# A change to a kernel

A Trainium2 kernel in raw Bass. Each change is traced through the code before it is run; then its result is given, and at the end why.

## The inputs

From the reference program:

~~~python
kernel_name = 'mk_sandwich_d2_jaxref_r8_a6d8a6'
~~~

The reference program's inputs, by name, type and shape:

~~~text
L0_attn_x: float32 [2, 512, 512]
L0_attn_wq: float32 [512, 512]
L0_attn_wk: float32 [512, 512]
L0_attn_wv: float32 [512, 512]
L0_attn_wo: float32 [512, 512]
L0_ffn_gate_w: float32 [1376, 512]
L0_ffn_up_w: float32 [1376, 512]
L0_ffn_down_w: float32 [512, 1376]
L0_ffn_gate_a: float32 [16, 512]
L0_ffn_gate_b: float32 [1376, 16]
L0_ffn_up_a: float32 [16, 512]
L0_ffn_up_b: float32 [1376, 16]
L0_ffn_down_a: float32 [16, 1376]
L0_ffn_down_b: float32 [512, 16]
L1_attn_Win: float32 [64, 512]
L1_attn_bin: float32 [64]
L1_attn_ln1_w: float32 [4, 64]
L1_attn_ln1_b: float32 [4, 64]
L1_attn_phz_re: float32 [4, 64]
L1_attn_phz_im: float32 [4, 64]
L1_attn_lc_re: float32 [4, 64]
L1_attn_lc_im: float32 [4, 64]
L1_attn_sc_lin: float32 [4, 64]
L1_attn_ln2_w: float32 [4, 64]
L1_attn_ln2_b: float32 [4, 64]
L1_attn_W1: float32 [4, 256, 64]
L1_attn_b1: float32 [4, 256]
L1_attn_W2: float32 [4, 64, 256]
L1_attn_b2: float32 [4, 64]
L1_attn_lnl_w: float32 [64]
L1_attn_lnl_b: float32 [64]
L1_attn_Wout: float32 [512, 64]
L1_attn_bout: float32 [512]
L1_ffn_w1: int32 [5504, 64]
L1_ffn_s1: float32 [11008]
L1_ffn_w2: int32 [5504, 64]
L1_ffn_s2: float32 [11008]
L1_ffn_w3: int32 [5504, 64]
L1_ffn_s3: float32 [11008]
~~~

## The kernel

This version passes the check below. Parts that the changes do not touch are left out, as marked.

~~~python
from collections import defaultdict
from contextlib import ExitStack
import concourse.bass as bass
from concourse import mybir
F32 = mybir.dt.float32
F32R = mybir.dt.float32r
BF16 = mybir.dt.bfloat16
I32 = mybir.dt.int32
ALU = mybir.AluOpType
ACT = mybir.ActivationFunctionType
AX_X = mybir.AxisListType.X
P = 128
B, S, D = 2, 512, 512
N = B * S
NT = N // P
TB = S // P
KD = D // P
H, HD = 32, 16
NPAIR = H // 2
F = 1376
HT = [(k * P, min(P, F - k * P)) for k in range((F + P - 1) // P)]
GROUPS = [(0, 4), (4, 8), (8, 11)]
RING = 5
STAGED = 6
CHUNKS = ((0, 4, 1, 5), (2, 6, 3, 7))
ORD = CHUNKS[0] + CHUNKS[1]
PROBS = 6
RANK = 16
GROUP4 = 64
C = 64
DEPTH, DFF = 4, 256
EPS = 1e-5
HALF = S // 2
TURN_LOW, TURN_HIGH = 32, 16
def sandwich(nc, a, out):
    es = ExitStack()
    sems = {}
    def sem(name):
        if name not in sems:
            sems[name] = es.enter_context(nc.semaphore(name))
        return sems[name]
    def sb(ctx, name, shape, dt=F32):
        return ctx.enter_context(nc.sbuf_tensor(name, shape, dt))
    with es:
        psum = es.enter_context(nc.psum_tensor("psum", [P, 8, 512], F32))
        bank = [psum[:, i, :] for i in range(8)]
        PAIRS = [(b, p) for b in range(B) for p in range(NPAIR)]
        x = sb(es, "x", [P, NT, D])
        xt_hi = sb(es, "xt_hi", [P, KD, N], F32R)
        xt_lo = sb(es, "xt_lo", [P, KD, N], F32R)
        with ExitStack() as first_q:
            sb(first_q, "beside_first_q", [P, 4, D])
            q_first = sb(first_q, "q_first", [P, 4, S], F32R)
        y = sb(es, "y", [P, NT, D])
        ident = sb(es, "ident", [P, P])
        ident16 = sb(es, "ident16", [P, 2, P], BF16)
        causal16 = sb(es, "causal16", [P, 2, P], BF16)
        neghalf = sb(es, "neghalf", [P, 4])
        bnst = sb(es, "bnst", [P, 6])
        mv = sb(es, "mv", [P, 8, NT, 2])
        ve = sb(es, "ve", [P, 8, NT])
        rstd = sb(es, "rstd", [P, 8, NT])
        xn = sb(es, "xn", [P, 2, D])
        shifts = sb(es, "shifts", [P, 5, 2], I32)
        low_rows = sb(es, "low_rows", [P, 3])
        at = ExitStack()
        with at:
            qk = sb(at, "qk", [P, 2, NT, D])
            v = sb(at, "v", [P, NT, H * (HD + 1) + 32 - (HD + 1)])
            w_hi = sb(at, "w_hi", [P, 3, KD, D], F32R)
            w_lo = sb(at, "w_lo", [P, 3, KD, D], F32R)
            rope_c = sb(at, "rope_c", [P, 2, TB, HD])
            rope_s = sb(at, "rope_s", [P, 2, TB, HD])
            negmax = sb(at, "negmax", [P, len(PAIRS), TB, 2])
            einv = sb(at, "einv", [P, len(PAIRS) // 2, TB, 4])
            with ExitStack() as sub:
                w_raw = sb(sub, "w_raw", [P, KD, D])
                rot_c = sb(sub, "rot_c", [P, 2, D])
                rot_s = sb(sub, "rot_s", [P, 2, D])
            with ExitStack() as first_k:
                sb(first_k, "beside_first_k", [P, 4, 2, S])
                k_first = sb(first_k, "k_first", [P, 4, S], F32R)
            with ExitStack() as sub:
                probs = sb(sub, "probs", [P, PROBS, 2, S])
                max_row = sb(sub, "max_row", [P, TB, P], F32R)
                ident_r = sb(sub, "ident_r", [P, P], F32R)
                with ExitStack() as early:
                    heads_t = sb(early, "heads_t", [P, 2, S])
                o_hi = sb(sub, "o_hi", [P, 2, KD, P], F32R)
                o_lo = sb(sub, "o_lo", [P, 2, KD, P], F32R)
        ff = ExitStack()
        with ff:
            chan = sb(ff, "chan", [P, 10, DEPTH])
            pw = sb(ff, "pw", [P, 8, DEPTH])
            low_turn = sb(ff, "low_turn", [P, 2, DEPTH, TURN_LOW])
            high_turn = sb(ff, "high_turn", [P, 2, DEPTH, TURN_HIGH + 1])
            turn_tmp = sb(ff, "turn_tmp", [P, 2, DEPTH, TURN_LOW // 2])
            carry = sb(ff, "carry", [P, 4, DEPTH])
            negmean, shift_x, off = (sb(ff, name, [P, NT]) for name in ("negmean", "shift_x", "off"))
            off_tmp = sb(ff, "off_tmp", [P, 3, NT])
            raw = sb(ff, "raw", [P, STAGED, D])
            wgu_hi = sb(ff, "wgu_hi", [P, 4, KD, P], F32R)
            wgu_lo = sb(ff, "wgu_lo", [P, 4, KD, P], F32R)
            lora_b = sb(ff, "lora_b", [P, F], F32R)
            lora_a_hi = sb(ff, "lora_a_hi", [P, KD, P], F32R)
            lora_a_lo = sb(ff, "lora_a_lo", [P, KD, P], F32R)
            lora_x = sb(ff, "lora_x", [P, 2, D], F32R)
            lora_x_hi = sb(ff, "lora_x_hi", [P, D], F32R)
            turns = sb(ff, "turns", [P, DEPTH, 2, HALF])
            wd_hi = sb(ff, "wd_hi", [P, RING, D], F32R)
            wd_lo = sb(ff, "wd_lo", [P, RING, D], F32R)
            h_hi = sb(ff, "h_hi", [P, RING, D], F32R)
            with ExitStack() as before:
                b_raw = sb(before, "b_raw", [P, F])
                b_hi = sb(before, "b_hi", [P, F], F32R)
                a_raw = sb(before, "a_raw", [P, KD, P])
            h_lo = sb(ff, "h_lo", [P, RING, D], F32R)
            sg = sb(ff, "sg", [P, 2, D])
            hf = sb(ff, "hf", [P, 2, D])
            with ExitStack() as first:
                side_d = sb(first, "side_d", [P, F + D], F32R)
                d_raw = sb(first, "d_raw", [P, F + D])
                d_hi = sb(first, "d_hi", [P, F + D], F32R)
            with ExitStack() as mx:
                g1 = sb(mx, "g1", [P, 2, B, HALF])
                ht, hb, hn, active, cos_in, sin_in, cos_out, sin_out = (
                    sb(mx, name, [P, HALF]) for name in ("ht", "hb", "hn", "active", "cos_in", "sin_in", "cos_out", "sin_out"))
                dscl = sb(mx, "dscl", [P, DEPTH, P])
                w1t = sb(mx, "w1t", [P, DEPTH, DFF])
                w2t = sb(mx, "w2t", [P, DEPTH, 2, C])
                wout = sb(mx, "wout", [P, D])
                bout = sb(mx, "bout", [P, D], F32R)
                one_rows = sb(mx, "one_rows", [P, P], F32R)
                win = sb(mx, "win", [P, KD, C])
                binb = sb(mx, "binb", [P, C])
                b2b = sb(mx, "b2b", [P, DEPTH, C])
                b1 = sb(mx, "b1", [P, DEPTH, 2])
                last = sb(mx, "last", [P, 2])
                mbn = sb(mx, "mbn", [P, 4, 6])
                mmv = sb(mx, "mmv", [P, 4, 2])
                var_eps = sb(mx, "var_eps", [P, 4])
                inv_dev = sb(mx, "inv_dev", [P, 4])
                less_mean = sb(mx, "less_mean", [P, 4])
                shift_h = sb(mx, "shift_h", [P, 4])
            with ExitStack() as mx:
                xt_mix = sb(mx, "xt_mix", [P, 2, KD, P])
            with ExitStack() as bias:
                sb(bias, "before_bias", [P, 1792])
                bout_raw = sb(bias, "bout_raw", [P, D])
                one_raw = sb(bias, "one_raw", [P, P])
            with ExitStack() as stage:
                sb(stage, "before_stage", [P, 6936])
                stage_w = sb(stage, "stage_w", [P, 2, D])
                stage_s = sb(stage, "stage_s", [P, 2, D])
        block = es.enter_context(nc.Block())
        ONE, TWO, TURN, FLIP, PV, PLACE, STACK, ALSO = range(8)
        FIRST_WO = [tau for tau in range(NT) if ORD[tau] < TB]
        THEN_WO = [tau for tau in range(NT) if ORD[tau] >= TB]
        NPR = len(PAIRS)
        NQ = NPR // 2
        PERIODS = []
        def first_wo(n, part):
            steps = (("o_turn", "o_hi", "o_lo"), ("wo",), ("y_wo",), ("y_stats", "y_rstd"), ("x_sum", "x_stats", "x_rstd"))[part]
            return [(ALSO, (what,) + (0,) * (part > 2) + (FIRST_WO[n],), 0) for what in steps]
        for m in range(-1, NQ + 1):
            now_a, now_b, next_a, next_b = range(2 * m, 2 * m + 4)
            ahead = m // 2 + 2 if m >= 0 and m % 2 == 0 else 0
            stack = m // 2 + 1 if m % 2 == 0 else 0
            todo = [(TURN, int(m < 0), 0), (TURN, int(m < 0), 1), (STACK, stack, 0), (TWO, now_a, 0), (ONE, next_a, 3), (PLACE, now_b, 0),
                    (TWO, now_a, 1), (ONE, next_a, 2), (PV, m - 1, 3), (TWO, now_b, 0), (TURN, ahead, 0), (ONE, next_a, 1),
                    (TWO, now_b, 1), (ONE, next_a, 0), (PV, m, 0), (TURN, ahead, 1),
                    (TWO, now_a, 2), (ONE, next_b, 3), (FLIP, m - 1, 0), (PV, m, 1), (TWO, now_b, 2), (ONE, next_b, 2), (PLACE, next_a, 0),
                    (TWO, now_a, 3), (ONE, next_b, 1), (PV, m, 2), (TWO, now_b, 3), (ONE, next_b, 0)]
            if m in (NQ - 4, NQ - 3):
                for c in range(2):
                    todo[8 + 10 * c:8 + 10 * c] = [(ALSO, ("w_hi", 1, 0, m - NQ + 4, c), 0), (ALSO, ("w_lo", 1, 0, m - NQ + 4, c), 0)]
            if m == NQ - 1:
                todo = [(TWO, now_a, 0), (PLACE, now_b, 0), (TWO, now_a, 1), *first_wo(0, 0), (PV, m - 1, 3), (TWO, now_b, 0), *first_wo(0, 1),
                        (TWO, now_b, 1), *first_wo(0, 2), *first_wo(1, 0), (PV, m, 0), (TWO, now_a, 2), (FLIP, m - 1, 0), *first_wo(1, 1),
                        (TWO, now_b, 2), *first_wo(1, 2), *first_wo(0, 3), (PV, m, 1), (TWO, now_a, 3), (PV, m, 2), (TWO, now_b, 3),
                        *first_wo(2, 0), *first_wo(0, 4)]
            if m == NQ:
                todo = [(PV, m - 1, 3), *first_wo(2, 1), (FLIP, m - 1, 0), *first_wo(2, 2), *first_wo(3, 0), *first_wo(1, 3), *first_wo(3, 1), *first_wo(3, 2)]
            PERIODS += [(what, p, i) for what, p, i in todo
                        if what == ALSO or (1 <= p < NPR // 4 if what in (TURN, STACK) else 0 <= p < (NQ if what in (FLIP, PV) else NPR))]
            if m == NQ - 2:
                three_pairs = sum(e[0] in (ONE, TWO, FLIP) for e in PERIODS)
        RINGED = [e for e in PERIODS if e[0] in (ONE, TWO, FLIP)]
        nth = {}
        for what in (ONE, TWO, FLIP):
            for n, e in enumerate([e for e in RINGED if e[0] == what]):
                nth[e] = n
        TWOS = [e for e in RINGED if e[0] == TWO]
        ring = {e: n % 3 if n < three_pairs else n % 2 for n, e in enumerate(RINGED)}
        EARLY = [("chan_in",), ("side_in", 0), ("side_in", 1)] + [("w_in", 1, 0, m, c) for m in range(STAGED // 3) for c in range(3)]
        EARLY += [e for what, e, _ in PERIODS if what == ALSO]
        def before_in_banks(e):
            n = RINGED.index(e)
            return next((RINGED[k] for k in range(n - 1, -1, -1) if ring[RINGED[k]] == ring[e]), None)
        def pair_of_banks(e):
            return psum[:, 2 * ring[e]:2 * ring[e] + 2, :]
        COMBOS = ((0, 0), (0, 1), (1, 0))
        ROPE_LAG = 3
        RAW = [w_raw[:, :, :], y[:, 0:KD, :], y[:, KD:2 * KD, :]]
        XT = (xt_hi, xt_lo)
        FIRST = 16
        slot_of = [n % 4 if n < FIRST else (n - FIRST) % PROBS for n in range(len(TWOS))]
        before_in_slot = [max((k for k in range(n) if slot_of[k] == slot_of[n]), default=None) for n in range(len(TWOS))]
        def probs_of(e):
            return probs[:, slot_of[nth[e]], :, :]
        def stacked(xt, g):
            if g < 4:
                return (q_first if xt is xt_hi else k_first)[:, g, :]
            return xt[:, 2 * (g // 4 % 2):2 * (g // 4 % 2) + 2, :].rearrange("p k n -> p (k n)")[:, g % 4 * S:(g % 4 + 1) * S]
        def q_stack(g):
            return stacked(xt_hi, g)
        def k_stack(g):
            return stacked(xt_lo, g)
        def turn_bank(g, i):
            return bank[6 + i if g == 1 else 6]
        def o_tile(tau, part):
            if tau in FIRST_WO:
                return XT[part][:, 0:2, :].rearrange("p k n -> p (k n)")[:, FIRST_WO.index(tau) * S:FIRST_WO.index(tau) * S + S].rearrange("p (k n) -> p k n", k=KD)
            return (o_hi, o_lo)[part][:, THEN_WO.index(tau) % 2, :, :]
        def o_bank(tau):
            return bank[4 if tau in FIRST_WO else 4 + THEN_WO.index(tau) % 2]
        def wo_bank(tau):
            return bank[5 if tau in FIRST_WO else THEN_WO.index(tau) % 2]
        def two_before(tau):
            n = THEN_WO.index(tau)
            return THEN_WO[n - 2] if n >= 2 else None
        def q_less_max(g):
            return w_hi[:, 1 + g % 4 // 2, 2 + g % 2, :]
        def turned_hi(G):
            return w_hi[:, 1 + G % 2, 0:2, :] if G else y[:, 0:2, :].bitcast(F32R)
        def turned_lo(G):
            return w_lo[:, 1 + G % 2, 0:2, :] if G else y[:, 2:4, :].bitcast(F32R)
        full13 = nc.dram_tensor("full13", (len(HT), 2, P, D), F32).ap()
        full2, merged_d = (nc.dram_tensor(name, (len(HT), P, D), F32).ap() for name in ("full2", "merged_d"))
        turned = nc.dram_tensor("turned", (2, 2, P, 4, S), F32).ap()
        PR, PI, LR, LI = 2, 3, 4, 5
        NM = len(HT)
        STEPS = [(s, ch, m) for s in (1, 3) for ch in range(2) for m in range(NM)]
        PRODUCTS = [(s, ch, m, g) for s, ch, m in STEPS for g in range(2)]
        TILES = [(s, ch, m, c) for s, ch, m in STEPS for c in range(3)]
        QUANT = [(m, c) for m in range(NM) for c in range(3)]
        GROUP_OF = [gq for gq, (m0, m1) in enumerate(GROUPS) for m in range(m0, m1)]
        def hid(m):
            return HT[m][1]
        def down_order(gq):
            ms = range(*GROUPS[gq])
            if gq < len(GROUPS) - 1:
                return [(j, m) for j in range(TB) for m in ms]
            return [(j, m) for j in range(2) for m in ms[:-1]] + [(j, ms[-1]) for j in range(2)] + [(j, m) for j in range(2, TB) for m in ms]
        def parts_of(s, part):
            items = [(k, i, j) for k in range(KD) for i, j in COMBOS] + ([None] if s == 1 else [])
            edge = (0, 5, 9, 13) if s == 1 else (0, 4, 8, 12)
            return items[edge[part]:edge[part + 1]]
        plan, todo = {}, {}
        def put(engine, us, *event, after=(), rank=1, lag=0.15):
            plan[event] = (engine, us, after, rank, lag)
        def xn_free(s, tau):
            if tau % TB >= 2 or s == 0:
                return ("xt", s, tau - 2)
            return ("xt", *((0, NT - 1), (2, TB - 1), (1, TB - 1), (1, NT - 1))[2 * s - 2 + tau // TB])
        def turned_tiles(s, ch):
            return [("xt_lo", s, TB * ch + j) for j in range(TB)]
        def xt_bank_free(s, tau):
            if s == 0:
                return [("xt_lo", 0, tau - 2)] if tau >= 2 else []
            if s == 2:
                return []
            if tau % TB >= 2:
                return [("xt_mix", 1, tau - 1)]
            return [("xt_lo", 2, j) for j in range(TB)] if tau >= TB else [("xt_lo", 0, NT - 2), ("merge", NM - 1), ("lora_x", 1)] if tau == 0 else [("xt_lo", 0, NT - 1)]
        def boundary(s, tau, ready):
            ch, rank = tau // TB, int(s < 2)
            put("DVE", 1.0, "y_stats", s, tau, after=(ready,), rank=rank)
            put("POOL", 0.9, "y_rstd", s, tau, after=(("y_stats", s, tau),), rank=0)
            put("DVE", 0.78 if s < 3 else 1.8, "x_sum", s, tau, after=(("y_rstd", s, tau),), rank=rank)
            if s < 3:
                put("DVE", 1.25, "x_stats", s, tau, after=(("x_sum", s, tau),), rank=rank)
                put("POOL", 1.3, "x_rstd", s, tau, after=(("x_stats", s, tau),), rank=0)
                put("ACT", 0.82, "xn", s, tau, after=(("x_rstd", s, tau), xn_free(s, tau), *([("wo", FIRST_WO[-1])] if s == 0 else [])))
                put("PE", 0.7, "xt", s, tau, after=(("xn", s, tau), *xt_bank_free(s, tau)), rank=0)
                if s == 1:
                    put("ACT", 0.65, "xt_mix", s, tau, after=(("xt", s, tau), ("win", tau - 2)), rank=0)
                    put("PE", 1.05, "win", tau, after=(("xt_mix", s, tau), ("merge", NM - 1), ("lora_x", 1), *([("h_zero", ch, 0)] if tau % TB == 2 else [])), rank=0)
                else:
                    put("ACT", 0.65, "xt_hi", s, tau, after=(("xt", s, tau),), rank=0)
                    put("DVE", 0.7, "xt_lo", s, tau, after=(("xt_hi", s, tau),), rank=rank)
            else:
                put("SP", 0.5, "out", tau, after=(("x_sum", s, tau),))
        def norm(ch, n, k):
            source = (("h_zero", ch, k) if n == 0 else ("h_conv", ch, n - 1, k) if n % 2 else ("h_mlp", ch, n - 1, k))
            put("DVE", 1.25, "h_stats", ch, n, k, after=(source,), rank=0)
            put("POOL", 1.15, "h_rstd", ch, n, k, after=(("h_stats", ch, n, k),), rank=0)
            put("ACT", 0.65, "h_norm", ch, n, k, after=(("h_rstd", ch, n, k),), rank=0)
            put("PE", 0.3, "h_turn", ch, n, k, after=(("h_norm", ch, n, k),), rank=0)
        def mixer(ch):
            for k in range(2):
                put("DVE", 0.3, "h_zero", ch, k, after=[("win", TB * ch + 2 * k + b) for b in range(B)] + [("mixer_in",), ("bout_lo",), ("turns", DEPTH - 1, 1)], rank=0)
            for l in range(DEPTH):
                n = 2 * l
                for k in range(2):
                    norm(ch, n, k)
                    put("ACT", 0.47, "active", ch, n, k, after=(("h_turn", ch, n, k),), rank=0)
                    put("DVE", 0.4, "cos_in", ch, n, k, after=(("active", ch, n, k), ("turns", l, 1)), rank=0)
                    put("POOL", 0.6, "sin_in", ch, n, k, after=(("active", ch, n, k), ("turns", l, 1)), rank=0)
                    before = [("cos_scan", ch, n, 0), ("sin_scan", ch, n, 0), ("carry", n - 2)] if k else [("carry", n)] if ch else [("decay",)]
                    put("DVE", 0.7, "cos_scan", ch, n, k, after=[("cos_in", ch, n, k)] + before, rank=0)
                    put("DVE", 0.7, "sin_scan", ch, n, k, after=(("sin_in", ch, n, k), ("cos_scan", ch, n, k)), rank=0)
# ... lines 313 to 316 left out
                if ch == 0:
                    put("DVE", 1.4, "carry", n, after=(("sin_out", ch, n, 1),), rank=1)
                for k in range(2):
                    norm(ch, n + 1, k)
# ... lines 321 to 326 left out
                    put("DVE", 0.28, "h_mlp", ch, n + 1, k, after=(("h_down", ch, n + 1, k), ("h_bias", ch, n + 1, k)), rank=0)
            n = 2 * DEPTH
            for k in range(2):
                norm(ch, n, k)
# ... lines 331 to 334 left out
        def up_bank_free(ch, n, k):
            return [("gate", ch, n, 0, 1)] if k else [("gate", ch, n - 2, 1, 1)] if n > 2 else [("h_zero", ch, 1)]
        def wout_bank_free(tau):
            return {1: [("gate", tau // TB, 2 * DEPTH - 1, 1, 1)], 3: [("xt_lo", 2, tau - 3)]}.get(tau % TB, [])
        last_main = [None]
        def main(us, *event, after=()):
            put("PE", us, *event, after=[*after, last_main[0]], rank=2, lag=0.0)
            last_main[0] = event
        def last_down(s, ch, m):
            gq = GROUP_OF[m]
            return ("down", s, ch, gq) + down_order(gq)[-1]
# ... lines 346 to 376 left out
        EVICT = ("part", "sum", "y_full")
# ... lines 378 to 397 left out
        def wo_product(n):
            tau = THEN_WO[n]
            main(2.9, "wo", tau, after=[("o_lo", tau)] + ([("y_wo", THEN_WO[n - 2])] if n >= 2 else []))
            put("ACT", 0.65, "y_wo", tau, after=(("wo", tau),), rank=0)
        def lora_tokens(ch):
            main(2.9, "lora_xa", ch, after=(("side_lo", 0), ("side_lo", 1), *turned_tiles(0, ch), ("merge", NM - 1 if ch else -1)))
            put("ACT", 0.65, "lora_xh", ch, after=(("lora_xa", ch),) + ((("gate_up", 1, 0, NM - 1, 1, 2),) if ch else ()), rank=0)
            put("DVE", 1.5, "lora_x", ch, after=(("lora_xh", ch),), rank=0)
        def ffn(s, ch):
            for m in range(NM):
                weights(s, ch, m)
                products(s, ch, m)
                for gq, (m0, m1) in enumerate(GROUPS):
                    if m == min(m1, NM - 1):
                        down(s, ch, gq)
            if s == 1 and ch == 0:
                lora_tokens(1)
            for j in range(TB):
                boundary(s, TB * ch + j, ("y_full", s, TB * ch + j))
# ... lines 417 to 442 left out
        for which, steps in (("p_low", 5), ("p_high", 4)):
            for k in range(steps):
                put("DVE", 1.4, which, k, after=((which, k - 1), ("p_abs",) if which == "p_low" else ("p_low", 4)), rank=3)
        for l in range(DEPTH):
            for k in range(2):
                put("DVE", 2.2, "turns", l, k, after=(("p_high", 3), ("side_lo", 2), ("wo", THEN_WO[-1]), ("turns", l, k - 1), ("full", 1, 0, 3 + l)), rank=3)
# ... lines 449 to 471 left out
        for nth_put, (e, (engine, us, deps, rank, lag)) in enumerate(plan.items()):
# ... lines 473 to 477 left out
        URGENT = {('boundary', 0, 0): 9, ('boundary', 1, 0): 387, ('boundary', 1, 1): -19, ('boundary', 2, 0): 48, ('boundary', 2, 1): 43, ('boundary', 3, 0): -31,
# ... lines 479 to 481 left out
        def part_of(what, *i):
# ... lines 483 to 494 left out
            if what in ("merged", "merge", "d_keep", "lora_xa", "lora_xh", "lora_x"):
                return "lora", 0, 0
            if what == "carry" or what[0:2] == "p_" or what in ("bout_hi", "bout_lo", "turns", "scales", "decay", "offsets", "out", "mixer_in") or not i or what[0:4] == "side" or what[-2:] == "wo" or what[0:2] == "o_":
                return "other", 0, 0
            return "mixer", i[0], 0
# ... lines 500 to 522 left out
        FLOW = EARLY + [e for e in FLOW if e not in EARLY]
# ... lines 524 to 529 left out
        def after(engine, e, *producer):
            assert order_of[producer] < order_of[e], (e, producer)
            engine.wait_ge(sem(producer[0]), counted[producer])
        def kept(engine, m, c):
            q = QUANT.index((m, c))
            engine.wait_ge(sem(f"quant_out{q % 2}"), 16 * (q // 2 + 1))
        def evicted(engine, e, gq, s, tau):
            after(engine, e, EVICT[gq], s, tau)
        def xt_bank(s, tau):
            return wout_bank(tau) if s == 2 else bank[(5, 7)[min(tau % TB, 1)] if s else 6 + tau % 2]
        def wout_bank(tau):
            return bank[(5, 6, 7, 5)[tau % TB]]
        def turn_cols(k):
            return bank[5 + 2 * k][:, 256 * k:256 * k + P]
        def back_cols(k):
            return bank[5 + 2 * k][:, 256 * k + P:256 * k + 2 * P]
        def up_cols(k, f):
            return slice(256 * (1 - k) + f * P, 256 * (1 - k) + f * P + P)
        def steps_of(k):
            return slice(k * P, (k + 1) * P)
        def by_batch(tile, k):
            return tile[:, steps_of(k)].rearrange("p (b c) -> p b c", b=B)
        def store_turned(queue, G, j, part):
            block, ready = ((turned_hi(G), "block_hi"), (turned_lo(G), "block_split"))[part]
            queue.wait_ge(sem(ready), 2 * G + j if G else 1)
            for h in range(2):
                for copy in range(3):
                    if part == (copy == 2 - j):
                        row = 64 * h + HD * copy
                        queue.dma_start(turned[G % 2, j, row:row + HD].rearrange("r p n -> (r p) n"),
                                        block[64 * h:64 * h + 64, j, :].bitcast(F32)).then_inc(sem(f"turned_out{G % 2}"), 16)
        @block.sync
        def _(sp):
# ... lines 563 to 585 left out
            def flow_step(e):
                what, *i = e
                if what == "side_in":
                    dst, name = ((a_raw[:, :, :], "lora_a"), (b_raw[:, :], "lora_b"), (d_raw[:, :], "lora_d"))[i[0]]
                    sp.dma_start(dst, a[name]).then_inc(sem(f"side_in{i[0]}"), 16)
                elif what == "chan_in":
                    sp.dma_start(chan[:, :, :], a["chan"]).then_inc(sem("chan_in"), 16)
                elif what == "w_in":
                    s, ch, m, c = i
# ... lines 595 to 661 left out
        def _(pool):
            pool_steps = [0]
            def link(ins):
                pool_steps[0] += 1
                ins.then_inc(sem("pool_step"), 1)
                pool.wait_ge(sem("pool_step"), pool_steps[0])
            def inv_std(n, t, stats, done):
                pool.wait_ge(sem(stats), t + 1)
                link(nc.gpsimd.tensor_scalar(ve[:, n, t:t + 1], mv[:, n, t, 1:2], EPS, None, ALU.add))
                link(nc.gpsimd.tensor_tensor(rstd[:, n, t:t + 1], ve[:, n, t:t + 1], neghalf[:, 0:1], ALU.pow))
                nc.gpsimd.tensor_scalar(ve[:, 7, t:t + 1], mv[:, n, t, 0:1], rstd[:, n, t:t + 1], -1.0, ALU.mult, ALU.mult).then_inc(sem(done), 1)
            def load_stacks(G):
                pool.wait_ge(sem(f"turned_out{G % 2}"), 12 * 16 * (G // 2 + 1))
                if G == 0:
                    pool.wait_ge(sem("w_split"), 3)
                elif G <= 2:
                    pool.wait_ge(sem("proj"), 3 * NT)
                else:
                    pool.wait_ge(sem("scores_t"), nth[TWO, 4 * G - 5, TB - 1] + 1)
                for j, xt in enumerate(XT if G else (q_first, k_first)):
                    half = xt[:, 2 * (G % 2):2 * (G % 2) + 2, :] if G else xt[:, :, :]
                    nc.gpsimd.dma_start(half.rearrange("p k n -> p (k n)"),
                                        turned[G % 2, j].rearrange("r p n -> r (p n)")).then_inc(sem(f"stack_in{G % 2}"), 16)
# ... lines 685 to 699 left out
            def split_wo(k):
                pool.wait_ge(sem("wo_in"), 16)
                nc.gpsimd.tensor_copy(w_hi[:, 0, k, :], RAW[2][:, k, :]).then_inc(sem("wo_hi"), 1)
                pool.wait_ge(sem("wo_hi"), k + 1)
                nc.gpsimd.tensor_tensor(w_lo[:, 0, k, :], RAW[2][:, k, :], w_hi[:, 0, k, :].bitcast(F32), ALU.subtract).then_inc(sem("wo_split"), 1)
            def flow_step(e):
# ... lines 706 to 732 left out
                elif what == "offsets":
                    cols = slice(TB * i[0], TB * i[0] + TB)
                    after(pool, e, "y_rstd", 2, TB * i[0] + TB - 1)
                    terms = [off_tmp[:, k, cols] for k in range(3)]
                    for k in range(3):
                        ins = nc.gpsimd.tensor_tensor(terms[k], mv[:, 2 * k + 1, cols, 0], rstd[:, 2 * k + 1, cols], ALU.mult)
# ... lines 739 to 741 left out
                elif what == "p_inv":
                    after(pool, e, "p_sq")
                    nc.gpsimd.tensor_tensor(pw[:, 1, :], pw[:, 0, :], neghalf[:, 0:4], ALU.pow).then_inc(sem("p_inv"), 1)
                elif what == "h_rstd":
                    after(pool, e, "h_stats", *i)
# ... lines 747 to 773 left out
                                            channel_multiplier=-1).then_inc(sem("probs"), 1)
# ... lines 775 to 777 left out
        def _(act):
            def xt_tile(s, t):
                if 0 <= t < NT:
                    act.wait_ge(sem(f"xt_psum{s}"), t + 1)
                    nc.scalar.activation(xt_hi[:, :, t * P:(t + 1) * P], bank[6 + t % 2][:, :].rearrange("p (k n) -> p k n", k=KD),
                                         ACT.Copy).then_inc(sem(f"xt_hi{s}"), 1)
            def norm_x(t):
                act.wait_ge(sem("x_rstd0"), t + 1)
                if t >= 2:
                    act.wait_ge(sem("xt_psum0"), t - 1)
                nc.scalar.activation(xn[:, t % 2, :], x[:, t, :], ACT.Identity, bias=ve[:, 7, t:t + 1], scale=rstd[:, 0, t:t + 1]).then_inc(sem("xn0"), 1)
# ... lines 789 to 811 left out
            def flow_step(e):
# ... lines 813 to 865 left out
                elif what == "decay":
                    after(act, e, "p_abs")
                    nc.scalar.activation(pw[:, 3, :], pw[:, 2, :], ACT.Tanh).then_inc(sem("decay"), 1)
                elif what == "w_hi":
                    s, ch, m, c = i
# ... lines 871 to 904 left out
                elif what == "active":
                    ch, n, k = i
                    after(act, e, "h_turn", ch, n, k)
                    nc.scalar.activation(active[:, steps_of(k)], turn_cols(k), ACT.Silu, bias=chan[:, 1, n // 2:n // 2 + 1],
                                         scale=chan[:, 0, n // 2:n // 2 + 1]).then_inc(sem("active"), 1)
                elif what == "gate":
                    ch, n, k, f = i
# ... lines 912 to 946 left out
        def _(dve):
            dve_steps = [0]
            def link(ins):
                dve_steps[0] += 1
                ins.then_inc(sem("dve_step"), 1)
                dve.wait_ge(sem("dve_step"), dve_steps[0])
            def stats(n, t, src, done):
                link(nc.vector.bn_stats(bnst[:, :], src))
                nc.vector.bn_aggr(mv[:, n, t, :], bnst[:, :]).then_inc(sem(done), 1)
                dve.wait_ge(sem(done), t + 1)
            def low_xt(s, t):
                dve.wait_ge(sem(f"xt_hi{s}"), t + 1)
                nc.vector.tensor_tensor(xt_lo[:, :, t * P:(t + 1) * P], bank[6 + t % 2][:, :].rearrange("p (k n) -> p k n", k=KD),
                                        xt_hi[:, :, t * P:(t + 1) * P].bitcast(F32), ALU.subtract).then_inc(sem(f"xt_ready{s}"), 1)
# ... lines 961 to 993 left out
            def flow_step(e):
# ... lines 995 to 1041 left out
                elif what == "side_lo":
# ... lines 1043 to 1046 left out
                    elif i[0] == 1:
                        ins = nc.vector.scalar_tensor_tensor(out=lora_b[:, :], in0=b_hi[:, :].bitcast(F32), scalar=low_rows[:, 0:1],
                                                             in1=b_raw[:, :], op0=ALU.mult, op1=ALU.add)
                    else:
# ... lines 1051 to 1111 left out
                elif what == "p_sq":
                    dve.wait_ge(sem("chan_in"), 16)
                    nc.vector.tensor_tensor(pw[:, 4, :], chan[:, PR, :], chan[:, PR, :], ALU.mult)
                    nc.vector.tensor_scalar(pw[:, 6, :], chan[:, LI, :], -1.0, None, ALU.mult)
                    link(nc.vector.tensor_tensor(pw[:, 5, :], chan[:, PI, :], chan[:, PI, :], ALU.mult))
                    link(nc.vector.tensor_tensor(pw[:, 5, :], pw[:, 4, :], pw[:, 5, :], ALU.add))
                    link(nc.vector.tensor_scalar(pw[:, 7, :], pw[:, 5, :], 0.0, None, ALU.is_equal))
                    nc.vector.tensor_tensor(pw[:, 0, :], pw[:, 5, :], pw[:, 7, :], ALU.add).then_inc(sem("p_sq"), 1)
                elif what == "p_abs":
                    after(dve, e, "p_inv")
                    nc.vector.tensor_tensor(low_turn[:, 1, :, 0], chan[:, PI, :], pw[:, 1, :], ALU.mult)
                    link(nc.vector.tensor_tensor(low_turn[:, 0, :, 0], chan[:, PR, :], pw[:, 1, :], ALU.mult))
                    link(nc.vector.tensor_tensor(low_turn[:, 0, :, 0], low_turn[:, 0, :, 0], pw[:, 7, :], ALU.add))
                    nc.vector.tensor_tensor(pw[:, 2, :], pw[:, 5, :], pw[:, 1, :], ALU.mult).then_inc(sem("p_abs"), 1)
                    dve.wait_ge(sem("p_abs"), 1)
                elif what == "p_low":
# ... lines 1128 to 1147 left out
                elif what == "scales":
                    dve.wait_ge(sem("chan_in"), 16)
                    after(dve, e, "side_lo", 2)
                    for l in range(DEPTH):
                        ins = nc.vector.tensor_scalar(dscl[:, l, :], ident[:, :], chan[:, 6, l:l + 1], None, ALU.mult)
                    ins.then_inc(sem("scales"), 1)
                elif what == "bout_lo":
# ... lines 1155 to 1157 left out
                elif what == "h_zero":
                    ch, k = i
                    after(dve, e, "turns", DEPTH - 1, 1)
                    dve.wait_ge(sem("mixer_in"), 160)
                    after(dve, e, "win", TB * ch + 2 * k + 1)
# ... lines 1163 to 1179 left out
                elif what in ("cos_scan", "sin_scan"):
                    ch, n, k = i
                    l, steps = n // 2, steps_of(k)
                    turned_in, scanned, start = ((cos_in, cos_out, (chan[:, LR, l:l + 1], carry[:, 0, l:l + 1])),
                                                 (sin_in, sin_out, (pw[:, 6, l:l + 1], carry[:, 1, l:l + 1])))[what == "sin_scan"]
                    if ch == 0 and n == 0:
                        after(dve, e, "decay")
                    after(dve, e, what.replace("scan", "in"), ch, n, k)
                    if k:
                        after(dve, e, what, ch, n, 0)
                    nc.vector.tensor_tensor_scan(scanned[:, steps], pw[:, 3, l:l + 1].to_broadcast([P, P]), turned_in[:, steps],
                                                 scanned[:, P - 1:P] if k else start[ch], ALU.mult, ALU.add).then_inc(sem(what), 1)
                elif what == "sin_out":
                    ch, n, k = i
                    after(dve, e, "sin_scan", ch, n, k)
                    nc.vector.tensor_tensor(sin_in[:, steps_of(k)], sin_out[:, steps_of(k)], turns[:, n // 2, 1, steps_of(k)],
                                            ALU.mult).then_inc(sem("sin_out"), 1)
                elif what == "carry":
                    l = i[0] // 2
                    after(dve, e, "sin_scan", 0, i[0], 1)
                    end_c, end_s, turn_c, turn_s = cos_out[:, HALF - 1:HALF], sin_out[:, HALF - 1:HALF], high_turn[:, 0, l, 8:9], high_turn[:, 1, l, 8:9]
                    nc.vector.tensor_tensor(carry[:, 2, l:l + 1], end_s, turn_s, ALU.mult)
                    link(nc.vector.tensor_tensor(carry[:, 3, l:l + 1], end_c, turn_s, ALU.mult))
                    nc.vector.scalar_tensor_tensor(out=carry[:, 0, l:l + 1], in0=end_c, scalar=turn_c, in1=carry[:, 2, l:l + 1],
                                                   op0=ALU.mult, op1=ALU.add)
                    link(nc.vector.scalar_tensor_tensor(out=carry[:, 1, l:l + 1], in0=end_s, scalar=turn_c, in1=carry[:, 3, l:l + 1],
                                                        op0=ALU.mult, op1=ALU.subtract))
                elif what in ("h_conv", "h_mlp"):
# ... lines 1208 to 1212 left out
                elif what == "affine":
                    ch, n, k = i
                    w, bias = (last[:, 0:1], last[:, 1:2]) if n == 2 * DEPTH else (chan[:, 7, n // 2:n // 2 + 1], chan[:, 8, n // 2:n // 2 + 1])
                    after(dve, e, "h_turn", ch, n, k)
                    nc.vector.tensor_scalar(active[:, steps_of(k)], turn_cols(k), w, bias, ALU.mult, ALU.add).then_inc(sem("affine"), 1)
# ... lines 1218 to 1247 left out
            def complex_mul(dst, ac, as_, bc, bs, t1, t2):
                nc.vector.tensor_tensor(t1, ac, bc, ALU.mult)
                link(nc.vector.tensor_tensor(t2, as_, bs, ALU.mult))
                link(nc.vector.tensor_tensor(dst[0], t1, t2, ALU.subtract))
                nc.vector.tensor_tensor(t1, ac, bs, ALU.mult)
                link(nc.vector.tensor_tensor(t2, as_, bc, ALU.mult))
                return nc.vector.tensor_tensor(dst[1], t1, t2, ALU.add)
            def double(table, n):
                last_c, last_s = (table[:, c, :, n - 1:n].to_broadcast([P, DEPTH, n]) for c in range(2))
                return complex_mul([table[:, c, :, n:2 * n] for c in range(2)], table[:, 0, :, 0:n], table[:, 1, :, 0:n], last_c, last_s,
                                   turn_tmp[:, 0, :, 0:n], turn_tmp[:, 1, :, 0:n])
            grid = [P, TURN_HIGH // 2, TURN_LOW]
            def square(ap):
                return ap.rearrange("p (i j) -> p i j", j=TURN_LOW)
# ... lines 1262 to 1264 left out
        def _(pe):
            def xt_tile(s, t):
                if 0 <= t < NT:
                    pe.wait_ge(sem(f"xn{s}"), t + 1)
                    if t >= 2:
                        pe.wait_ge(sem(f"xt_ready{s}"), t - 1)
                    for k in range(KD):
                        ins = nc.tensor.transpose(bank[6 + t % 2][:, k * P:(k + 1) * P], xn[:, t % 2, k * P:(k + 1) * P], ident[:, :])
                    ins.then_inc(sem(f"xt_psum{s}"), 1)
            def split_product(dst, lhs, rhs, ks, start=True, stop=True):
                todo = [(k, i, j) for k in ks for i, j in COMBOS]
                for n, (k, i, j) in enumerate(todo):
                    ins = nc.tensor.matmul(dst, lhs(i, k), rhs(j, k), start=start and n == 0, stop=stop and n == len(todo) - 1)
                return ins
            def turn_block(g, j, dst):
                b, c = divmod(g, KD)
                for t in range(TB):
                    ins = nc.tensor.transpose(dst[:, t * P:(t + 1) * P], qk[:, j, TB * b + t, c * P:(c + 1) * P], ident[:, :])
                return ins
            pe.wait_ge(sem("ident_in"), 16)
            W = (w_hi, w_lo)
# ... lines 1286 to 1308 left out
            def ring_free(e):
                before = before_in_banks(e)
                if before is None:
                    n = RINGED.index(e)
                    pe.wait_ge(sem("rotated"), 2 * NT - 2 + n)
                    pe.wait_ge(sem("v_ready"), NT - 1 + n // 2)
                else:
                    reader = {ONE: "row_max", TWO: "exp", FLIP: "o_ready"}[before[0]]
                    pe.wait_ge(sem(reader), nth[before] + 1)
            def masked(dst, lhs, rhs, diagonal):
                for h in range(2):
                    rows = slice(64 * h, 64 * h + 64)
                    nc.tensor.matmul(dst[:, h, :], lhs[rows, :], rhs[rows, :], start=True, stop=False)
                for half in range(2):
                    for h in range(2):
                        rows = slice(64 * h, 64 * h + 64)
                        ins = nc.tensor.matmul(dst[:, h, diagonal + 64 * half:diagonal + P], ident16[rows, half, :],
                                               causal16[rows, half, 64 * half:P], start=False, stop=half == 1)
                return ins
            halves, places = 1, 0
            def flow_step(e):
# ... lines 1330 to 1399 left out
                elif what == "gate_up":
# ... lines 1401 to 1414 left out
                    for item in parts_of(s, part):
                        if item is None:
                            ins = nc.tensor.matmul(bank[q % 3][0:n, :], lora_b[:, HT[m][0]:HT[m][0] + n], lora_x[:, g, :], start=False, stop=True)
                        else:
                            k, hi_w, hi_x = item
# ... lines 1420 to 1473 left out
                elif what == "wout":
                    tau = i[0]
                    k, b = tau % TB // 2, tau % B
                    rows = slice(C * b, C * b + C)
                    after(pe, e, "affine", tau // TB, 2 * DEPTH, k)
                    after(pe, e, "bout_lo")
                    for free in wout_bank_free(tau):
# ... lines 1481 to 1526 left out
                    pe.wait_ge(sem("probs"), nth[TWO, 2 * g + 1, i] + 1)
# ... lines 1528 to 1538 left out
def kernel(**inputs):
# ... lines 1540 to 1544 left out
    A = {k: np.asarray(w) for k, w in inputs.items()}
# ... lines 1546 to 1569 left out
    def tiles(w):
        w = np.concatenate([w[:, perm], np.zeros((len(HT) * P - F, D), w.dtype)], 0)
        return w.reshape(len(HT), P, KD, P).transpose(0, 3, 2, 1)
# ... lines 1573 to 1581 left out
    arr["lora_a"] = side_a.T.reshape(KD, P, P).transpose(1, 0, 2)
    arr["lora_b"] = side_b
    side = np.zeros((P, F + D), f32)
    side[0:3 * RANK] = np.tile(np.concatenate([A["L0_ffn_down_a"], A["L0_ffn_down_b"].T[:, perm]], 1), (3, 1))
# ... lines 1586 to 1591 left out
    def bytes_of(w, rows, cols):
        return np.concatenate([w, w], axis=1).reshape(rows, cols)
# ... lines 1594 to 1609 left out
    arr["w1_t"] = np.concatenate([w1, w1], 0)
    arr["w2_t"] = A["L1_attn_W2"].transpose(0, 2, 1).reshape(DEPTH, 2, P, C).transpose(2, 0, 1, 3)
    arr["wout_t"] = np.concatenate([A["L1_attn_Wout"].T[:, perm]] * 2, 0)
    row_of = (row[:, None] % C == 0) | (row[:, None] % C == RANK)
    arr["bout"] = np.where(row_of, A["L1_attn_bout"][perm], np.float32(0))
    arr["one_rows"] = np.broadcast_to(row_of, (P, P)).astype(f32)
    arr["bin"] = A["L1_attn_bin"]
    arr["b2"] = A["L1_attn_b2"].reshape(DEPTH * C)
    names = ("ln1_w", "ln1_b", "phz_re", "phz_im", "lc_re", "lc_im", "sc_lin", "ln2_w", "ln2_b", "b2")
    ch = np.stack([A["L1_attn_" + n].T for n in names], 1)
    arr["chan"] = np.concatenate([ch, ch], 0)
    arr["b1"] = A["L1_attn_b1"].reshape(DEPTH, 2, P).transpose(2, 0, 1)
    la = np.stack([A["L1_attn_lnl_w"], A["L1_attn_lnl_b"]], 1)
    arr["last"] = np.concatenate([la, la], 0)
    nc = bacc.Bacc("TRN2", target_bir_lowering=False, num_devices=1)
    arrays, aps = {}, {}
    for name, w in arr.items():
        w = np.ascontiguousarray(w)
        arrays["in_" + name] = w
        aps[name] = nc.dram_tensor("in_" + name, w.shape, _mybir.dt.from_np(w.dtype), kind="ExternalInput").ap()
    out = nc.dram_tensor("out", (N, D), F32, kind="ExternalOutput").ap()
# ... lines 1631 to 1636 left out
~~~

## The check

Each version is built for the chip and then run in the instruction-level simulator with its race detector on. The run must end, and the outputs must be finite and agree with the reference within bounds. A version can fail by a data race, a semaphore race, a deadlock, NaN or inf, wrong values, a read of memory that it has not written, or a refusal by the build. The simulator fills memory that was never written with NaN and refuses most reads of bytes that still belong to an earlier tile.

## Change 1, to the kernel above

~~~diff
--- before.py
+++ after.py
@@ -67,6 +67,7 @@
         with at:
             qk = sb(at, "qk", [P, 2, NT, D])
             v = sb(at, "v", [P, NT, H * (HD + 1) + 32 - (HD + 1)])
+            sb(at, "beside_w", [P, 96])
             w_hi = sb(at, "w_hi", [P, 3, KD, D], F32R)
             w_lo = sb(at, "w_lo", [P, 3, KD, D], F32R)
             rope_c = sb(at, "rope_c", [P, 2, TB, HD])
@@ -91,21 +92,21 @@
         ff = ExitStack()
         with ff:
             chan = sb(ff, "chan", [P, 10, DEPTH])
-            pw = sb(ff, "pw", [P, 8, DEPTH])
             low_turn = sb(ff, "low_turn", [P, 2, DEPTH, TURN_LOW])
             high_turn = sb(ff, "high_turn", [P, 2, DEPTH, TURN_HIGH + 1])
             turn_tmp = sb(ff, "turn_tmp", [P, 2, DEPTH, TURN_LOW // 2])
             carry = sb(ff, "carry", [P, 4, DEPTH])
             negmean, shift_x, off = (sb(ff, name, [P, NT]) for name in ("negmean", "shift_x", "off"))
-            off_tmp = sb(ff, "off_tmp", [P, 3, NT])
             raw = sb(ff, "raw", [P, STAGED, D])
             wgu_hi = sb(ff, "wgu_hi", [P, 4, KD, P], F32R)
             wgu_lo = sb(ff, "wgu_lo", [P, 4, KD, P], F32R)
-            lora_b = sb(ff, "lora_b", [P, F], F32R)
             lora_a_hi = sb(ff, "lora_a_hi", [P, KD, P], F32R)
             lora_a_lo = sb(ff, "lora_a_lo", [P, KD, P], F32R)
             lora_x = sb(ff, "lora_x", [P, 2, D], F32R)
+            lora_b = sb(ff, "lora_b", [P, F], F32R)
             lora_x_hi = sb(ff, "lora_x_hi", [P, D], F32R)
+            pw = sb(ff, "pw", [P, 8, DEPTH])
+            off_tmp = sb(ff, "off_tmp", [P, 3, NT])
             turns = sb(ff, "turns", [P, DEPTH, 2, HALF])
             wd_hi = sb(ff, "wd_hi", [P, RING, D], F32R)
             wd_lo = sb(ff, "wd_lo", [P, RING, D], F32R)
~~~

### Trace

1. The diff by hunk.
   - Hunk 1: an unnamed 96-column fp32 tensor before `w_hi`. `w_hi`, `w_lo`, `rope_c`, `rope_s`, `negmax`, `einv` and the three following sub-stacks (`w_raw`.., `k_first`, `probs`..`o_lo`) move up 96 words.
   - Hunk 2: `pw` (32 words) and `off_tmp` (24) move to just before `turns`; `lora_b` (1376) moves behind `lora_x`. No semaphore, bank or shape changes.

2. Word offsets from the common base of `at` and `ff`. `qk` is [0,8192), `v` [8192,12664) with 559 words per tile. `w_hi` was [12664,18808), now [12760,18904). `w_lo` was [18808,24952), now [18904,25048). `probs` was [25720,31864), now [25816,31960). `o_hi` was [32504,33528), now [32600,33624). `o_lo` ended at 34552, now 34648.

3. `ff` offsets. `low_turn` was at 72, now 40; `raw` was [656,3728), now [600,3672); `wgu_lo` ended at 7824, now 7768. `lora_a_hi`/`lora_a_lo` are now [7768,8792), `lora_x` [8792,9816), `lora_b` [9816,11192), `lora_x_hi` [11192,11704), `pw` [11704,11736), `off_tmp` [11736,11760). `turns` stays at 11760, since 56 + 1376 words only changed place. Everything behind is unmoved. `stage_s` ends at 35080, above 34648, so the peak does not grow.

4. Do early `raw` and `wgu` writes meet live `qk`? `raw` touched q tiles 1 to 7 and still does; slot 5, [3160,3672), meets tiles 6 and 7 as before. The last TURN has `ahead` = 10//2+2 = 7 at m = 10; the early `w_hi` events come at m = 12 and 13. The `wgu` ends stay in k tiles 3 and 7. The waits on `w_in` are left out (flow_step), but the tiles covered are unchanged.

5. Do early `a_raw` [24240,24752) and `b_raw` [21488,22864) meet new `w_lo` parts? `turned_lo` for even G, `w_lo[:, 1, 0:2]`, is [20952,21976): overlapped before too. For odd G it is [23000,24024), beyond `b_raw`. `a_raw` lies in `w_lo[:, 2, 2:4]`, [24024,25048), as before. No new pair arises.

6. `pw` is the serious question: it left dead `qk` for `v` tile 6, [11546,12105), which batch 1 reads until `(PV, NQ - 1, 2)`. `p_sq` waits only `dve.wait_ge(sem("chan_in"), 16)`. What holds it behind PV? `FLOW = EARLY + [...]`, and EARLY contains every ALSO event, so `("o_lo", FIRST_WO[3])` stands ahead of `p_sq`. At m = NQ, `first_wo(3, 0)` follows the last PV and FLIP.

7. Is `o_lo` on the Vector engine? Its body is left out. By the printed pattern of `low_xt` it subtracts the rounded part from a PSUM bank (`o_bank`). The Trainium skill's PSUM page bars GpSimd from PSUM, and a two-tensor subtract is not an ACTIVATE, which leaves Vector. Its source is `o_turn` on TensorE, issued after the last PV. The TensorE page states that matmuls start and complete in program order, so that semaphore covers all reads of `v`. The wait on Vector therefore precedes `p_sq`, subject to the partly unseen emission loop.

8. `lora_b` formerly met `v` tiles 0 and 1, now 2 to 5. Its writer is `nc.vector.scalar_tensor_tensor(out=lora_b[:, :], ...` in `side_lo` 1, also absent from EARLY: the same order closes it. `lora_a_hi`/`lora_a_lo` now meet k tile 7 of `qk` and `v` tiles 0 and 1, all batch 0 or long dead.

9. Later users of `pw`: `p_inv` waits `p_sq`, `decay` waits `p_abs`, both through semaphores. `off_tmp` is written on Pool after `("y_rstd", 2, ...)`, far past attention. `turns` waits for the last `wo`.

10. Does shifted `w_hi[:, 0]`, [12760,14808), reach another `wd_hi` slot? Slot 1 ends at 14832; slots 0 and 1 as before. `w_lo[:, 0]`, [18904,20952), meets `wd_lo` slot 4 and `h_hi` slots 0 to 3 (to 20976), the same set.

11. Shifted `probs`: `d_raw` now spans slots 2 and 3 instead of 2 to 4. `d_hi` newly reaches slot 3, last used by TWO 127 ((127-16)%6 = 3), but `d_raw`, its source, already covered slot 3. `w1t`, `w2t`, `wout` and `bout` keep their slots.

12. Shifted `o_hi`: slot 0 now ends at 33112 and meets `stage_w` at 33032, which is new. `stage_w[0]`, [33032,33544), already met slot 1, used by the last `wo`, n = 3; slot 0's last use, n = 2, precedes it on TensorE. `stage_s[0]` newly meets `o_lo` slot 0 and likewise already met slot 1. The loads at 32368 to 32954 met slot 0 before as well.

13. Weighing: no access found lacks an order. The riskiest is `p_sq` writing `pw` over live `v`, closed by EARLY placing `o_lo` of the fourth first tile ahead of it on Vector. The remaining doubt is the left-out emission code. The forecast is a pass.

Verdict before the run: it passes the check (chance of passing: 85 in 100).

### Result

The version passed the check. It also gave the right result on a Trainium2 chip.

## Why change 1 passed

A near version failed with a data race:

~~~text
RaceCondition: Single-core race (core 0)
WRITE(chan) without proper synchronization with prior op READ(v) which is PE instruction #1452, but this WRITE is only synchronized with PE instructions through #1414. The current op is SDMA packets on HWDGE queue of SP (qSPDynamicHW) engines 0,1,2,3,4,5,6,7,8,9,10,11,12,13,14,15 (#111 on engine 0).
Prior Instruction I-8186 :  PE Matmult wait:S[probs]>=86 out=[dt.float32@psum_set+3840:[[4096, 32], [1, 256]]] in=[dt.float32@probs_set+2048:[[6144, 128], [1, 256]], dt.float32@v_set+3490:[[4472, 128], [1, 32]]] start_tensor_calc=False stop_tensor_calc=False tile_size=(128, 32) tile_position=(0, 0) 
[cut]
~~~

From that version to this one:

~~~diff
--- before.py
+++ after.py
@@ -92,10 +92,10 @@
         ff = ExitStack()
         with ff:
-            pw = sb(ff, "pw", [P, 8, DEPTH])
+            chan = sb(ff, "chan", [P, 10, DEPTH])
             low_turn = sb(ff, "low_turn", [P, 2, DEPTH, TURN_LOW])
             high_turn = sb(ff, "high_turn", [P, 2, DEPTH, TURN_HIGH + 1])
             turn_tmp = sb(ff, "turn_tmp", [P, 2, DEPTH, TURN_LOW // 2])
+            carry = sb(ff, "carry", [P, 4, DEPTH])
             negmean, shift_x, off = (sb(ff, name, [P, NT]) for name in ("negmean", "shift_x", "off"))
-            off_tmp = sb(ff, "off_tmp", [P, 3, NT])
             raw = sb(ff, "raw", [P, STAGED, D])
             wgu_hi = sb(ff, "wgu_hi", [P, 4, KD, P], F32R)
@@ -106,6 +106,6 @@
             lora_b = sb(ff, "lora_b", [P, F], F32R)
             lora_x_hi = sb(ff, "lora_x_hi", [P, D], F32R)
-            chan = sb(ff, "chan", [P, 10, DEPTH])
-            carry = sb(ff, "carry", [P, 4, DEPTH])
+            pw = sb(ff, "pw", [P, 8, DEPTH])
+            off_tmp = sb(ff, "off_tmp", [P, 3, NT])
             turns = sb(ff, "turns", [P, DEPTH, 2, HALF])
             wd_hi = sb(ff, "wd_hi", [P, RING, D], F32R)
~~~

The bytes most at risk are the 56 words now behind `lora_x_hi`. In this version `pw` fills [11704,11736), counted from the start of `qk`. That is words 3512 to 3543 of `v`, inside tile 6, which batch 1's PV matmuls read. The first writer is `p_sq`. Its only printed wait is `dve.wait_ge(sem("chan_in"), 16)`, but `FLOW = EARLY + [...]` puts `o_lo` of the fourth first tile ahead of it. `o_lo` depends on an `o_turn` that follows the last PV on TensorE, where matmuls complete in program order (TensorE skill page).

The near version put `chan` at the same start, 11704. Its writer is `sp.dma_start(chan[:, :, :], a["chan"])`, first in `EARLY`, with no wait in its branch. The message names the pair: a matmul reading `v_set+3490` for 32 words, so words 3490 to 3521, against the SP DMA. The two share words 3512 to 3521. The DMA was ordered only after PE #1414, and the read is #1452. Here `chan` stays at the front, over `qk` tile 0.

The rule, from the code and the message: reused bytes need a writer ordered after their last reader.

The trace in hindsight. The forecast was right. Steps 6 and 7 decided it: `pw` over live `v` tile 6, held by the `EARLY` order on the Vector engine. Step 7 placed `o_lo` on the Vector engine by inference, since its body and the emission loop are left out; the pass shows no race there in the simulator, and the chip run gave the right result. Step 8 likewise relied on that order for `side_lo`. Step 12 omitted new pairs, among them these two: `stage_w[1]`, [33544,34056), now meets `o_hi` slot 1, which ends at 33624 and ended at 33528 before, and `stage_s[1]`, [34568,35080), now meets `o_lo` slot 1, which ends at 34648 and ended at 34552 before. The lines that order them are left out; the run reported no race.

To carry over. When buffers in a reused region swap places, find for each the first writer and what it waits for: a DMA issued early with no wait cannot take bytes that a later compute write, ordered behind the last reader, can.
